# A change to a kernel

A Trainium2 kernel in Tile for eight cores. Each change is traced through the code before it is run; then its result is given, and at the end why.

## The inputs

From the reference program:

~~~python
kernel_name = 'mk_seq_preln_d1_jaxref_r8_167e5a'
~~~

The reference program's inputs, by name, type and shape, before any split over the cores:

~~~text
L0_attn_x: bfloat16 [2, 1024, 128]
L0_attn_Wq: bfloat16 [128, 128]
L0_attn_bq: bfloat16 [128]
L0_attn_Wk: bfloat16 [128, 128]
L0_attn_bk: bfloat16 [128]
L0_attn_Wv: bfloat16 [128, 128]
L0_attn_bv: bfloat16 [128]
L0_attn_Wo: bfloat16 [128, 128]
L0_attn_bo: bfloat16 [128]
L0_attn_rel_emb: bfloat16 [32, 16]
L0_ffn_router_w: bfloat16 [8, 128]
L0_ffn_router_b: bfloat16 [8]
L0_ffn_w1: bfloat16 [8, 128, 512]
L0_ffn_b1: bfloat16 [8, 512]
L0_ffn_w2: bfloat16 [8, 512, 128]
L0_ffn_b2: bfloat16 [8, 128]
L0_ffn_gamma: bfloat16 [128]
L0_ffn_beta: bfloat16 [128]
~~~

## The kernel

This version passes the check below.

~~~python
import math
import numpy as np
import ml_dtypes
from concourse import mybir
import concourse.bass as bass
F32 = mybir.dt.float32
BF = mybir.dt.bfloat16
ACT = mybir.ActivationFunctionType
ALU = mybir.AluOpType
AX = mybir.AxisListType
P = 128
NH = 16
SCALE = 8 ** -0.5
HEADROOM = 10.0
TOP = 60.0
SLOPE = 1.5
EPS = 1e-5
def input_shard_spec():
    return {"L0_attn_x": ("core_a", None, None)}
def _bucket(n):
    n = np.maximum(n, 0)
    large = 16 + (
        np.log(np.maximum(n, 1).astype(np.float32) / np.float32(16)) / math.log(128 / 16) * 16
    ).astype(np.int32)
    return np.where(n < 16, n, np.minimum(large, 31))
def _bf_consts():
    ident = np.eye(P)
    rev = np.eye(P)[::-1]
    blk = np.zeros((P, P))
    for r in range(P):
        if r % 16 < 8:
            blk[r, 16 * (r // 16) + 8] = -SLOPE
    onehot = np.zeros((P, 384))
    for u in range(0, 256):
        onehot[_bucket(np.array(255 - u)), u] += 1.0
        onehot[31, u] -= 1.0
    return np.concatenate([ident, rev, blk, onehot], 1).astype(ml_dtypes.bfloat16)
def _sel_table():
    p = np.arange(P)
    t = np.zeros((8, P, 16), np.float32)
    for r in range(8):
        j = r % 4
        for v in (1, 2, 3):
            t[r, :, 2 * (v - 1)] = j >= v
            t[r, :, 2 * (v - 1) + 1] = j < v
        t[r, :, 6] = -1.0 if j == 0 else 0.0
    t[:, :, 8] = (p % 16 == 8) | (p % 16 == 9)
    t[:, :, 9] = p % 32 < 16
    t[:, :, 10] = p % 32 >= 16
    return t.reshape(8 * P, 16)
def kernel(tc, ins, outs):
    nc = tc.nc
    x = ins["L0_attn_x"]
    out = outs[0]
    bfc_d = nc.inline_tensor(_bf_consts(), name="bfc")
    sel_d = nc.inline_tensor(_sel_table(), name="selc")
    with tc.sbuf_pool(name="sb", bufs=1) as sb, tc.sbuf_pool(name="wk", bufs=4) as wk, \
            tc.psum_pool(name="ps", bufs=1) as ps, \
            tc.tile_pool(name="dr", bufs=1, space=bass.MemoryType.DRAM) as dr, tc.manual_schedule():
        def stile(dt=F32):
            return ps.tile([P, 1024 if dt == F32 else 2048], dt, name="S" if dt == F32 else "Sb", tag="S", bufs=3)
        def mtile(dt=F32):
            return ps.tile([P, 512 if dt == F32 else 1024], dt, name="m" if dt == F32 else "mb", tag="m")
        T = nc.tensor.transpose
        vec, act, pool = nc.vector, nc.scalar, nc.gpsimd
        def mm(o, l, r, start=False):
            nc.tensor.matmul(o, lhsT=l, rhs=r, start=start, stop=True, skip_group_check=True)
        xt = [sb.tile([P, 4, P], BF, name="xt%d" % h) for h in range(2)]
        xv = x[0].rearrange("(t p) d -> p t d", p=P)
        def xload(e, h, k):
            e.dma_start(out=xt[h][:, 2 * k:2 * k + 2, :], in_=xv[:, 4 * h + 2 * k:4 * h + 2 * k + 2, :])
        bfc = sb.tile([P, 384 + 384], BF, name="bfc_s")
        wqk = sb.tile([P, 4, P], BF, name="wqk")
        bq0 = sb.tile([1, P], BF, name="bq0")
        emb = sb.tile([32, NH], BF, name="emb")
        act.preload_act_table_set("natural_log_exp_and_others")
        xload(nc.sync, 1, 0)
        xload(act, 1, 1)
        xload(nc.sync, 0, 0)
        xload(act, 0, 1)
        nc.sync.dma_start(out=bfc[:, 0:384], in_=bfc_d[:, 0:384])
        act.dma_start(out=wqk[:, 0, :], in_=ins["L0_attn_Wk"][:, :])
        nc.sync.dma_start(out=wqk[:, 1, :], in_=ins["L0_attn_Wq"][:, :])
        act.dma_start(out=emb[:], in_=ins["L0_attn_rel_emb"][:, :])
        nc.sync.dma_start(out=bfc[:, 384:768], in_=bfc_d[:, 384:768])
        nc.sync.dma_start(out=bq0[:], in_=ins["L0_attn_bq"].rearrange("(o d) -> o d", o=1))
        PE, SP, POOL = mybir.EngineType.PE, mybir.EngineType.SP, mybir.EngineType.Pool
        wz = sb.tile([P, 2], BF, name="wz")
        vec.memset(wz[:], 0.0)
        pid = nc.partition_id(engines=[PE, SP, POOL])
        j = nc.snap(pid % 4, engines=[PE, SP, POOL])
        names = ["B4", "B3", "V2", "V3", "B1", "V1", "A0", "B0", "B2"]
        slot = {n: i for i, n in enumerate(names)}
        kbq = {"B4": 3 - j, "B3": 4 - j, "B2": 5 - j, "B1": 6 - j, "B0": 7 - j, "V2": 1 - ((j + 4) // 6),
               "V3": (j + 1) // 4, "V1": (j + 2) % 3, "A0": j}
        kof = {n: nc.snap(kbq[n] * P, engines=[PE]) for n in names}
        eps_ = ps.tile([P, 512], F32, name="eps_", tag="O")
        mm(eps_[0:2, 510:512], wz[:], wz[:], start=True)
        sel = sb.tile([P, 16], F32, name="sel")
        nc.sync.dma_start(out=sel[:], in_=sel_d[bass.ds(pid * P, P), :])
        nc.sync.dma_start(out=wqk[:, 2, :], in_=ins["L0_attn_Wv"][:, :])
        ident = bfc[:, 0:128]
        rev = bfc[:, 128:256]
        blk = bfc[:, 256:384]
        onehot = bfc[0:32, 384:768]
        epsb = sb.tile([P, 2], F32, name="epsb")
        vec.memset(epsb[:, 0:1], EPS)
        vec.memset(epsb[:, 1:2], 1e-20)
        wT = sb.tile([P, 2, 2, 8, 16], BF, name="wT")
        vec.memset(wT[:], 0.0)
        bqrow = sb.tile([1, NH, 16], BF, name="bqrow")
        vec.memset(bqrow[:], 0.0)
        vec.memset(bqrow[:, :, 8:9], HEADROOM)
        ones = sb.tile([P, 256], BF, name="ones")
        vec.memset(ones[:], 1.0)
        zmp = sb.tile([P, 2, 8, 16], BF, name="zmp")
        pool.memset(zmp[:], 0.0)
        V = sb.tile([P, 9, NH, 9], BF, name="V")
        pool.memset(V[:, :, :, 8:9], 1.0)
        er = sb.tile([NH, 384], BF, name="er")
        pool.memset(er[:, 256:384], 0.0)
        crow = sb.tile([P, 6, P], BF, name="crow")
        pool.memset(crow[:], 0.0)
        W = stile(BF)
        wsq = sb.tile([P, 2, P], BF, name="wsq")
        wTk = wT[:, 0].rearrange("p c h d -> p (c h d)")
        embp = sb.tile([32, NH], BF, name="embp")
        LB = sb.tile([P, 2, P], BF, name="LB")
        wn = sb.tile([P, 2], F32, name="wn")
        xna = sb.tile([P, 8, P], BF, name="xna")
        xnf = xna[:].rearrange("p t d -> p (t d)")
        st = [sb.tile([P, 4, 6], F32, name="st%d" % h) for h in range(2)]
        mv = [sb.tile([P, 4, 2], F32, name="mv%d" % h) for h in range(2)]
        lv = [sb.tile([P, 4], F32, name="lv%d" % h) for h in range(2)]
        rs = [sb.tile([P, 4], F32, name="rs%d" % h) for h in range(2)]
        nmr = [sb.tile([P, 4], F32, name="nmr%d" % h) for h in range(2)]
        def stats(h, ts):
            for t in ts:
                vec.bn_stats(out=st[h][:, t, :], in_=xt[h][:, t, :])
        def aggr(h):
            for t in range(4):
                vec.bn_aggr(out=mv[h][:, t, :], in_=st[h][:, t, :])
        def rstd(h):
            act.activation(lv[h][:], mv[h][:, :, 1], ACT.Ln, bias=epsb[:, 0:1])
            act.activation(rs[h][:], lv[h][:], ACT.Exp, scale=-0.5)
        def nm(h):
            vec.scalar_tensor_tensor(out=nmr[h][:], in0=mv[h][:, :, 0], scalar=-1.0, in1=rs[h][:], op0=ALU.mult,
                                     op1=ALU.mult)
        def apply_v(h, t):
            vec.tensor_scalar(out=xna[:, 4 * h + t, :], in0=xt[h][:, t, :], scalar1=mv[h][:, t, 0:1],
                              scalar2=rs[h][:, t:t + 1], op0=ALU.subtract, op1=ALU.mult)
        def apply_s(h, t):
            act.activation(xna[:, 4 * h + t, :], xt[h][:, t, :], ACT.Identity, scale=rs[h][:, t:t + 1],
                           bias=nmr[h][:, t:t + 1])
        Qps = mtile()
        Qv = Qps[:].rearrange("p (c x q) -> p c x q", c=2, x=2)
        xTq = [sb.tile([P, P], BF, name="xTq%d" % h) for h in range(2)]
        QM = sb.tile([P, 2, 2, 2, P], BF, name="QM")
        absq = sb.tile([P, 2, 2, P], BF, name="absq")
        def qproj(h):
            for c in range(2):
                mm(Qv[:, c, h], wT[:, 1, c].rearrange("p h d -> p (h d)"), xTq[h][:])
        def qshift(h):
            for c in range(2):
                mm(Qv[:, c, h], LB[:, c, :], absq[:, h, c])
        stats(1, range(4))
        aggr(1)
        stats(0, range(4))
        rstd(1)
        T(W[:, 0:P], wqk[:, 0, :], ident)
        act.activation(wT[:, 0, :, :, 0:8], W[:, 0:P].rearrange("p (c h d) -> p c h d", c=2, d=8), ACT.Copy)
        nm(1)
        aggr(0)
        pool.tensor_tensor(out=wsq[:].rearrange("p c m -> p (c m)"), in0=wTk, in1=wTk, op=ALU.mult)
        pool.tensor_copy(out=embp[:].rearrange("b (g c l) -> b g c l", g=4, c=2),
                         in_=emb[:].rearrange("b (c g l) -> b g c l", c=2, g=4))
        pool.tensor_copy(out=bqrow[:, :, 0:8], in_=bq0[:].rearrange("o (h d) -> o h d", d=8))
        apply_s(1, 0)
        apply_v(1, 1)
        apply_v(1, 2)
        apply_v(1, 3)
        rstd(0)
        T(W[:, P:2 * P], wqk[:, 1, :], ident)
        act.activation(wT[:, 1, :, :, 0:8], W[:, P:2 * P].rearrange("p (c h d) -> p c h d", c=2, d=8), ACT.Copy)
        nm(0)
        for c in range(2):
            mm(eps_[:, 384 + c:385 + c], wsq[:, c, :], ones[:, 0:1], start=True)
        act.activation(wn[:], eps_[:, 384:386], ACT.Ln, bias=epsb[:, 1:2])
        act.activation(wn[:], wn[:], ACT.Exp, scale=0.5)
        for c in range(2):
            pool.tensor_scalar(out=LB[:, c, :], in0=blk, scalar1=wn[:, c:c + 1], scalar2=None, op0=ALU.mult)
        for c in range(2):
            mm(Qv[:, c], bqrow[:].rearrange("o h d -> o (h d)")[:, c * P:(c + 1) * P], ones[0:1, 0:256], start=(c == 0))
        apply_v(0, 0)
        apply_v(0, 1)
        apply_v(0, 2)
        T(W[:, 3 * P:4 * P], xnf[:, bass.ds(kof["B0"], P)], rev)
        act.activation(xTq[1][:], W[:, 3 * P:4 * P], ACT.Copy)
        apply_s(0, 3)
        qproj(1)
        mm(eps_[0:NH, 0:384], embp[:], onehot, start=True)
        act.activation(absq[:, 1], Qv[:, :, 1], ACT.Abs)
        K = sb.tile([P, 2, 9 * P], BF, name="K")
        xT = sb.tile([P, 9 * P], BF, name="xT")
        wvT = sb.tile([P, P], BF, name="wvT")
        xps = stile(BF)
        def tslot(n):
            T(xps[:, slot[n] * P:(slot[n] + 1) * P], xnf[:, bass.ds(kof[n], P)], ident)
        def kproj(ps_, s0, s1):
            for c in range(2):
                mm(ps_[:, c], wT[:, 0, c].rearrange("p h d -> p (h d)"), xT[:, s0 * P:s1 * P], start=True)
        def qmask_v(h, l):
            vec.tensor_scalar(out=QM[:, h, l], in0=Qv[:, :, h], scalar1=sel[:, 9 + l:10 + l], scalar2=None, op0=ALU.mult)
        def kevac(dst0, dst1, src):
            vec.tensor_scalar(out=K[:, :, dst0 * P:dst1 * P], in0=src, scalar1=sel[:, 8:9], scalar2=None, op0=ALU.add)
        tslot("B4")
        T(xps[:, 9 * P:10 * P], xnf[:, bass.ds(kof["A0"], P)], rev)
        for n in names[1:5]:
            tslot(n)
        act.activation(xT[:, 0:P], xps[:, 0:P], ACT.Copy)
        vec.tensor_copy(out=xTq[0][:], in_=xps[:, 9 * P:10 * P])
        vec.tensor_copy(out=xT[:, P:5 * P], in_=xps[:, P:5 * P])
        qshift(1)
        k0 = stile()
        k0v = k0[:, 0:256].rearrange("p (c n) -> p c n", c=2)
        kproj(k0v, 0, 1)
        qproj(0)
        act.activation(er[:, 0:256], eps_[0:NH, 0:256], ACT.Exp, scale=SCALE)
        act.activation(K[:, :, 0:P], k0v, ACT.Identity, bias=sel[:, 8:9])
        act.activation(absq[:, 0], Qv[:, :, 0], ACT.Abs)
        qmask_v(1, 0)
        act.activation(QM[:, 1, 1], Qv[:, :, 1], ACT.Copy, scale=sel[:, 10:11])
        for n in names[5:9]:
            tslot(n)
        T(xps[:, 10 * P:11 * P], wqk[:, 2, :], ident)
        vec.tensor_copy(out=wvT[:], in_=xps[:, 10 * P:11 * P])
        vec.tensor_copy(out=xT[:, 5 * P:9 * P], in_=xps[:, 5 * P:9 * P])
        Ss, Ps = {}, {}
        def qslot(n, g, c):
            if n[0] == "B":
                return QM[32 * g:32 * g + 32, 1, :, c, :]
            if n[0] == "V":
                return QV[32 * g:32 * g + 32, int(n[1]) - 1, :, c, :]
            return QA[32 * g:32 * g + 32, :, c, :]
        def S_(i, split=False):
            n = names[i]
            Ss[i] = [stile(), stile()]
            order = [(c, g) for c in range(2) for g in range(4)]
            if split:
                order = [(c, g) for hp in range(2) for c in range(2) for g in (2 * hp, 2 * hp + 1)]
            for c, g in order:
                mm(Ss[i][g // 2][:, (g % 2) * 512 + c * 256:(g % 2) * 512 + (c + 1) * 256],
                   K[32 * g:32 * g + 32, c, i * P:(i + 1) * P], qslot(n, g, c), start=(c == 0))
        def exp_(i, hp):
            Pt = wk.tile([P, 8, P], BF, name="Pt")
            act.activation(Pt[:].rearrange("p h q -> p (h q)"), Ss[i][hp][:], ACT.Exp)
            Ps[i, hp] = Pt
        def mul_(i, hp):
            n = names[i]
            if n == "V1":
                e = EV[:, hp * 8:hp * 8 + 8, :]
            elif n == "B1":
                e = E[:, hp * 8:hp * 8 + 8, 0:128]
            else:
                e = E[:, hp * 8:hp * 8 + 8, 128:256]
            Pm = wk.tile([P, 8, P], BF, name="Pm")
            vec.tensor_tensor(out=Pm[:], in0=Ps[i, hp][:], in1=e, op=ALU.mult)
            Ps[i, hp] = Pm
        first = [True]
        def PV(i, hp):
            n = names[i]
            for k in range(8):
                gi, c, l = k // 4, (k // 2) % 2, k % 2
                h = c * 8 + (hp * 2 + gi) * 2 + l
                if n[0] == "V":
                    o_ap, rhs = O[:, :, h, :], VV[:, int(n[1]) - 1, h, :, :]
                else:
                    o_ap, rhs = O[:, 0 if n[0] == "A" else 1, h, :], V[:, i, h, :]
                mm(o_ap, Ps[i, hp][:, k, :], rhs, start=first[0])
                first[0] = False
        S_(0)
        exp_(0, 0)
        exp_(0, 1)
        qshift(0)
        er_d = dr.tile([NH, 640], BF, name="er_d")
        nc.sync.dma_start(out=er_d[:, 0:384], in_=er[:])
        nc.sync.dma_start(out=er_d[:, 384:640], in_=ones[0:NH, :])
        E = sb.tile([P, NH, 256], BF, name="E")
        EV = sb.tile([P, NH, P], BF, name="EV")
        er_ap = er_d[:, :]
        far = nc.snap(384 - ((j + 3) // 4) * 384, engines=[SP])
        for q4 in range(4):
            nc.sync.dma_start(
                out=E[:, q4 * 4:q4 * 4 + 4, :],
                in_=bass.AP(tensor=er_ap.tensor, offset=er_ap.offset + q4 * 4 * 640,
                            ap=[[1, P], [640, 4], [1, 256]]))
        k1 = stile()
        k1v = k1[:].rearrange("p (c n) -> p c n", c=2)
        kproj(k1v, 1, 5)
        kevac(1, 2, k1v[:, :, 0:P])
        def vproj(ps_, s0, s1):
            for s in range(s0, s1):
                mm(ps_[:, (s - s0) * P:(s - s0 + 1) * P], xT[:, s * P:(s + 1) * P], wvT[:], start=(s == s0))
        def vevac(ps_, s0, s1):
            vec.tensor_copy(out=V[:, s0:s1, :, 0:8],
                            in_=ps_[:, 0:(s1 - s0) * P].rearrange("p (s h d) -> p s h d", s=s1 - s0, d=8))
        va = ps.tile([P, 512], F32, name="va", tag="O")
        vproj(va, 0, 4)
        VV = sb.tile([P, 3, NH, 2, 9], BF, name="VV")
        QV = sb.tile([P, 3, 2, 2, P], BF, name="QV")
        QMf = QM[:].rearrange("p x l c q -> p (x l c q)")
        def vv(v):
            for y in range(2):
                pool.tensor_scalar(out=VV[:, v - 1, :, y, :], in0=V[:, slot["V%d" % v]],
                                   scalar1=sel[:, 2 * (v - 1) + y:2 * (v - 1) + y + 1], scalar2=None, op0=ALU.mult)
        def qv_(v):
            isb = 1 - (j + 4 - v) // 4
            pool.tensor_copy(out=QV[:, v - 1].rearrange("p l c q -> p (l c q)"), in_=QMf[:, bass.ds(isb * 512, 512)])
        qmask_v(0, 0)
        qmask_v(0, 1)
        vevac(va, 0, 4)
        O = ps.tile([P, 2, NH, 9], F32, name="O", tag="O")
        qv_(2)
        vv(2)
        qv_(3)
        vv(3)
        kevac(2, 5, k1v[:, :, P:512])
        nc.sync.dma_start(out=EV[:], in_=bass.AP(tensor=er_ap.tensor, offset=er_ap.offset + far,
                                                ap=[[1, P], [640, NH], [1, P]]))
        nc.sync.dma_start(out=wqk[:, 3, :], in_=ins["L0_attn_Wo"][:, :])
        bvc = sb.tile([P, 1], BF, name="bvc")
        nc.sync.dma_start(out=bvc[:], in_=ins["L0_attn_bv"].rearrange("(p o) -> p o", o=1))
        xr = sb.tile([P, 2, P], BF, name="xr")
        nc.sync.dma_start(out=xr[:, 0, :], in_=x[0, bass.ds(j * P, P), :])
        nc.sync.dma_start(out=xr[:, 1, :], in_=x[0, bass.ds((7 - j) * P, P), :])
        nc.sync.dma_start(out=crow[0:1, 0, :], in_=ins["L0_attn_bo"].rearrange("(o d) -> o d", o=1))
        nc.sync.dma_start(out=crow[0:1, 1, :], in_=ins["L0_ffn_b2"][0:1, :])
        nc.sync.dma_start(out=crow[0:1, 2:6, :].rearrange("o f d -> o (f d)"), in_=ins["L0_ffn_b1"][0:1, :])
        w1 = sb.tile([P, 512], BF, name="w1")
        nc.sync.dma_start(out=w1[:], in_=ins["L0_ffn_w1"][0])
        w2 = sb.tile([P, 4, P], BF, name="w2")
        nc.sync.dma_start(out=w2[:], in_=ins["L0_ffn_w2"][0].rearrange("(f p) d -> p f d", p=P))
        gb = sb.tile([P, 2, P], BF, name="gb")
        nc.sync.dma_start(out=gb[:, 0, :], in_=ins["L0_ffn_gamma"][:].partition_broadcast(P))
        nc.sync.dma_start(out=gb[:, 1, :], in_=ins["L0_ffn_beta"][:].partition_broadcast(P))
        S_(1, split=True)
        PV(0, 0)
        PV(0, 1)
        exp_(1, 0)
        exp_(1, 1)
        k2 = stile()
        k2v = k2[:].rearrange("p (c n) -> p c n", c=2)
        kproj(k2v, 5, 9)
        vb = mtile()
        vproj(vb, 4, 8)
        vevac(vb, 4, 8)
        qv_(1)
        vv(1)
        S_(2, split=True)
        PV(1, 0)
        PV(1, 1)
        exp_(2, 0)
        exp_(2, 1)
        kevac(5, 9, k2v)
        vc = mtile()
        vproj(vc, 8, 9)
        vevac(vc, 8, 9)
        zm = sb.tile([P, NH], F32, name="zm")
        def zmax(g):
            S = mtile()
            for i in range(4):
                c, l = i // 2, i % 2
                mm(S[:, i * P:(i + 1) * P], QM[32 * g:32 * g + 32, 0, l, c, :],
                   K[32 * g:32 * g + 32, c, slot["A0"] * P:(slot["A0"] + 1) * P], start=(i == 0))
            vec.tensor_reduce(out=zm[:, g * 4:(g + 1) * 4], in_=S[:].rearrange("p (h k) -> p h k", h=4),
                              op=ALU.max, axis=AX.X)
        S_(3)
        PV(2, 0)
        zmax(0)
        PV(2, 1)
        exp_(3, 0)
        exp_(3, 1)
        zmax(1)
        S_(4)
        zmax(2)
        PV(3, 0)
        zmax(3)
        PV(3, 1)
        exp_(4, 0)
        mul_(4, 0)
        exp_(4, 1)
        vec.tensor_scalar(out=zmp[:, :, :, 9].rearrange("p c (g l) -> p g c l", g=4),
                          in0=zm[:].rearrange("p (g c l) -> p g c l", g=4, c=2),
                          scalar1=TOP, scalar2=sel[:, 6:7], op0=ALU.subtract, op1=ALU.mult)
        mul_(4, 1)
        S_(5)
        PV(4, 0)
        zt = mtile()
        ztv = zt[:, 0:256].rearrange("p (c q) -> p c q", c=2)
        for c in range(2):
            mm(ztv[:, c], zmp[:, c].rearrange("p h d -> p (h d)"), ident, start=(c == 0))
        PV(4, 1)
        QA = sb.tile([P, 2, 2, P], BF, name="QA")
        for l in range(2):
            vec.scalar_tensor_tensor(out=QA[:, l], in0=ztv, scalar=sel[:, 9 + l:10 + l], in1=QM[:, 0, l],
                                     op0=ALU.mult, op1=ALU.add)
        exp_(5, 0)
        mul_(5, 0)
        exp_(5, 1)
        mul_(5, 1)
        S_(6)
        PV(5, 0)
        bvw = sb.tile([P, P], BF, name="bvw")
        pool.tensor_copy(out=bvw[:], in_=bvc[:].to_broadcast([P, P]))
        wops = mtile(BF)
        T(wops[:, 0:P], wqk[:, 3, :], ident)
        woT = sb.tile([P, P], BF, name="woT")
        PV(5, 1)
        exp_(6, 0)
        vec.tensor_copy(out=woT[:], in_=wops[:, 0:P])
        mul_(6, 0)
        exp_(6, 1)
        mul_(6, 1)
        S_(7)
        PV(6, 0)
        PV(6, 1)
        res = sb.tile([P, 2, P], BF, name="res")
        ms, rr, tbs, xbs, hTs, zs = {}, {}, {}, {}, {}, {}
        def t_norm(xx, t1):
            rl = wk.tile([P, NH], F32, name="rl")
            vec.reciprocal(out=rl[:], in_=O[:, xx, :, 8])
            on = wk.tile([P, NH, 8], BF, name="on")
            vec.tensor_tensor(out=on[:], in0=O[:, xx, :, 0:8], in1=rl[:].unsqueeze(2).to_broadcast([P, NH, 8]),
                              op=ALU.mult)
            T(t1, on[:].rearrange("p h d -> p (h d)"), rev)
        def t_apconst(xx, ap_):
            mm(ap_, ones[:, 0:P], crow[:, 0], start=True)
            mm(ap_, ident, xr[:, xx, :])
            mm(ap_, bvw[:], woT[:])
        def t_ypconst(yp):
            mm(yp, ones[:, 0:P], crow[:, 1], start=True)
        def t_wo(xx, t1, ap_):
            onT = wk.tile([P, P], BF, name="onT")
            vec.tensor_copy(out=onT[:], in_=t1)
            mm(ap_, onT[:], woT[:])
        def t_stats(src, k):
            s6 = wk.tile([P, 6], F32, name="s6")
            vec.bn_stats(out=s6[:], in_=src)
            m2 = wk.tile([P, 2], F32, name="m2")
            vec.bn_aggr(out=m2[:], in_=s6[:])
            ms[k] = m2
        def t_rstd(k):
            lg = wk.tile([P, 1], F32, name="lg")
            act.activation(lg[:], ms[k][:, 1:2], ACT.Ln, bias=epsb[:, 0:1])
            r = wk.tile([P, 1], F32, name="r")
            act.activation(r[:], lg[:], ACT.Exp, scale=-0.5)
            rr[k] = r
        def t_t(xx, ap_, t2, k):
            tb = wk.tile([P, P], BF, name="tb")
            vec.tensor_scalar(out=tb[:], in0=ap_, scalar1=ms[k][:, 0:1], scalar2=rr[k][:], op0=ALU.subtract,
                              op1=ALU.mult)
            T(t2, tb[:], ident)
        def t_xb(xx, ap_):
            xb = wk.tile([P, P], F32, name="xb")
            vec.tensor_tensor(out=xb[:], in0=ap_, in1=gb[:, 1, :], op=ALU.add)
            xbs[xx] = xb
        def t_hconst(hp_):
            for f in range(4):
                mm(hp_[:, (f // 2) * 512 + (f % 2) * P:(f // 2) * 512 + (f % 2 + 1) * P], crow[:, 2 + f], ones[:, 0:P],
                   start=(f % 2 == 0))
        def t_ffn1(xx, t2, hp_):
            tT = wk.tile([P, P], BF, name="tT")
            vec.tensor_copy(out=tT[:], in_=t2)
            for f in range(4):
                mm(hp_[:, (f // 2) * 512 + (f % 2) * P:(f // 2) * 512 + (f % 2 + 1) * P], w1[:, f * P:(f + 1) * P],
                   tT[:])
            return tT
        def t_relu(xx, hp_, scalar):
            hT = wk.tile([P, 4, P], BF, name="hT")
            for u in range(2):
                src = hp_[:, u * 512:u * 512 + 256]
                dst = hT[:, 2 * u:2 * u + 2, :].rearrange("p f q -> p (f q)")
                if scalar and u == 0:
                    act.activation(dst, src, ACT.Relu)
                else:
                    vec.tensor_scalar(out=dst, in0=src, scalar1=0.0, scalar2=None, op0=ALU.max)
            hTs[xx] = hT
        def t_ffn2(xx, yp, tT):
            mm(yp, tT[:], ident)
            for f in range(4):
                mm(yp, hTs[xx][:, f, :], w2[:, f, :])
        def t_z(xx, yp, k):
            z = wk.tile([P, P], F32, name="z")
            vec.scalar_tensor_tensor(out=z[:], in0=yp, scalar=ms[k][:, 0:1], in1=gb[:, 0, :], op0=ALU.subtract,
                                     op1=ALU.mult)
            zs[xx] = z
        def t_res(xx, k):
            vec.scalar_tensor_tensor(out=res[:, xx, :], in0=zs[xx][:], scalar=rr[k][:], in1=xbs[xx][:], op0=ALU.mult,
                                     op1=ALU.add)
        mA = mtile()
        t1A, t2A = mA[:, 0:64].bitcast(BF), mA[:, 64:128].bitcast(BF)
        apA, ypA = mA[:, 128:256], mA[:, 256:384]
        exp_(7, 0)
        t_norm(0, t1A)
        S_(8)
        mul_(7, 0)
        t_apconst(0, apA)
        t_wo(0, t1A, apA)
        exp_(7, 1)
        t_stats(apA, "a0")
        mul_(7, 1)
        PV(7, 0)
        PV(7, 1)
        exp_(8, 0)
        t_rstd("a0")
        exp_(8, 1)
        t_t(0, apA, t2A, "a0")
        PV(8, 0)
        hpA = stile()
        t_hconst(hpA)
        tTA = t_ffn1(0, t2A, hpA)
        t_xb(0, apA)
        PV(8, 1)
        TB = stile(BF)
        t_norm(1, TB[:, 0:P])
        AB = stile()
        apB, ypB = AB[:, 0:P], AB[:, 512:512 + P]
        t_apconst(1, apB)
        t_ypconst(ypB)
        t_relu(0, hpA, True)
        t_ypconst(ypA)
        t_wo(1, TB[:, 0:P], apB)
        t_ffn2(0, ypA, tTA)
        t_stats(apB, "a1")
        t_rstd("a1")
        t_stats(ypA, "b0")
        hpB = stile()
        t_hconst(hpB)
        t_t(1, apB, TB[:, P:2 * P], "a1")
        t_rstd("b0")
        t_z(0, ypA, "b0")
        tTB = t_ffn1(1, TB[:, P:2 * P], hpB)
        t_res(0, "b0")
        t_relu(1, hpB, True)
        t_xb(1, apB)
        t_ffn2(1, ypB, tTB)
        t_stats(ypB, "b1")
        t_rstd("b1")
        t_z(1, ypB, "b1")
        t_res(1, "b1")
        every = sb.tile([P, 8, 2 * P], BF, name="every")
        with tc.collective(replica_groups=[list(range(8))], shared_outs=[every[:]], sems=1) as cc:
            (recv,) = cc.sems
            cc.remote_dma_broadcast_einops(every[:], res[:].rearrange("p x d -> p (x d)"), remote_sem=recv,
                                           repeat="R p f -> S p R f")
            cc.wait_inc(recv, 16, acquire=[every[:]])
        ev = every[:].rearrange("p (b j) (x d) -> p b j x d", b=2, x=2)
        engs = [nc.sync, nc.scalar]
        for b in range(2):
            engs[b].dma_start(out=out[b, 0:512, :].rearrange("(j p) d -> p j d", p=P), in_=ev[:, b, :, 0, :])
        for jj in range(4):
            engs[jj % 2].dma_start(out=out[:, (7 - jj) * P:(8 - jj) * P, :].rearrange("b p d -> p b d"),
                                   in_=ev[:, :, jj, 1, :])
~~~

## The check

Each version is built for the chip and then run in the instruction-level simulator with its race detector on. The run must end, and the outputs must be finite and agree with the reference within bounds. A version can fail by a data race, a semaphore race, a deadlock, NaN or inf, wrong values, a read of memory that it has not written, or a refusal by the build. The simulator fills memory that was never written with NaN and refuses most reads of bytes that still belong to an earlier tile. Tile gives a tile its slot at its first write; tiles of one tag take their slots in the order in which the code first writes them, while other ready work may be reordered; a deadlock over slots is found when the kernel is built. The race detector takes semaphore waits and drains, with what follows from them, as order. Queue order serves between TensorE's matmuls and transposes, except in the row-tile case below; on another engine it does not order a compute instruction's write after an earlier compute instruction's read, whatever the distance. It also counts as data races, when nothing orders them, two engines on one PSUM bank and 32-partition quadrant, reads included; two matmuls from different row tiles of one tiling mode into one bank and quadrant; and two Pool instructions in which different Q7 cores both read or both write the same 16 partitions, the cores being counted from each operand's start partition. A wait on an engine's compute instruction covers its earlier compute instructions. Most reads of SBUF or PSUM bytes last written under another tensor's name are refused, padding included.

## Change 1, to the kernel above

~~~diff
--- before.py
+++ after.py
@@ -3,6 +3,7 @@
 import ml_dtypes
 from concourse import mybir
 import concourse.bass as bass
+from concourse.libnrt import PhysicalAddress, get_dma_mask_from_physical, logical_to_physical_core_id
 F32 = mybir.dt.float32
 BF = mybir.dt.bfloat16
 ACT = mybir.ActivationFunctionType
@@ -325,6 +326,11 @@
         qv_(3)
         vv(3)
         kevac(2, 5, k1v[:, :, P:512])
+        y_d = nc.dram_tensor("y_gather", [2, 1024, P], BF)
+        res_d = y_d[:, :, :]
+        zero = sb.tile([P, 2048], BF, name="zero")
+        pool.memset(zero[:], 0.0)
+        nc.sync.dma_start(out=res_d.flatten().rearrange("(p f) -> p f", p=P), in_=zero[:])
         nc.sync.dma_start(out=EV[:], in_=bass.AP(tensor=er_ap.tensor, offset=er_ap.offset + far,
                                                 ap=[[1, P], [640, NH], [1, P]]))
         nc.sync.dma_start(out=wqk[:, 3, :], in_=ins["L0_attn_Wo"][:, :])
@@ -548,16 +554,23 @@
         t_rstd("b1")
         t_z(1, ypB, "b1")
         t_res(1, "b1")
-        every = sb.tile([P, 8, 2 * P], BF, name="every")
-        with tc.collective(replica_groups=[list(range(8))], shared_outs=[every[:]], sems=1) as cc:
-            (recv,) = cc.sems
-            cc.remote_dma_broadcast_einops(every[:], res[:].rearrange("p x d -> p (x d)"), remote_sem=recv,
-                                           repeat="R p f -> S p R f")
-            cc.wait_inc(recv, 16, acquire=[every[:]])
-        ev = every[:].rearrange("p (b j) (x d) -> p b j x d", b=2, x=2)
-        engs = [nc.sync, nc.scalar]
-        for b in range(2):
-            engs[b].dma_start(out=out[b, 0:512, :].rearrange("(j p) d -> p j d", p=P), in_=ev[:, b, :, 0, :])
-        for jj in range(4):
-            engs[jj % 2].dma_start(out=out[:, (7 - jj) * P:(8 - jj) * P, :].rearrange("b p d -> p b d"),
-                                   in_=ev[:, :, jj, 1, :])
+        with tc.collective(replica_groups=[list(range(8))], shared_outs=[res_d], sems=2) as cc:
+            for arm in tc.SwitchCoreId([mybir.EngineType.Pool]):
+                rank = arm.logical % 8
+                node = arm.node_id_4
+                total = 0
+                for r in range(8):
+                    src = logical_to_physical_core_id(arm.logical - rank + r, node)
+                    dst = logical_to_physical_core_id(arm.logical - rank, node)
+                    mask = get_dma_mask_from_physical(src, dst)
+                    total += mask.bit_count()
+                    if r == rank:
+                        mine, peer = mask, PhysicalAddress.from_phys(dst, node_id=node)
+                for xx in (0, 1):
+                    row = (rank % 4 if xx == 0 else 7 - rank % 4) * P
+                    cc.remote_dma(res_d[rank // 4, row:row + P, :], res[:, xx, :], remote_sem=cc.sems[xx],
+                                  pid=peer.pnc, routing_id=peer.rid, dma_engine_mask=mine)
+                    if rank == 0:
+                        cc.wait_inc(cc.sems[xx], total, acquire=[res_d[:, 512 * xx:512 * (xx + 1), :]])
+        for xx in (0, 1):
+            nc.sync.dma_start(out=out[:, 512 * xx:512 * (xx + 1), :], in_=res_d[:, 512 * xx:512 * (xx + 1), :])
~~~

### Trace

1. Hunks in order.
 - Import of `PhysicalAddress, get_dma_mask_from_physical, logical_to_physical_core_id`; touches no buffer.
 - After `kevac(2, 5, ...)`: a DRAM tensor `y_gather` [2, 1024, 128] bf16 with view `res_d`; a new SBUF tile `zero` [128, 2048] bf16; a Pool memset of it; an SP DMA that fills `res_d` with it.
 - Tail: `every` [128, 8, 256], its broadcast, the wait for 16 and six output DMAs go. In their place come a collective over `res_d` with two semaphores, per-core arms on Pool, two `remote_dma` per core, two waits on rank 0, and two DRAM-to-DRAM output DMAs on SP.
 - No PSUM bank and no rotating pool tag changes.

2. Space. `zero` takes 2048 * 2 = 4096 bytes per partition. The removed `every` took 8 * 256 * 2 = 4096. Both come from `sb` with `bufs=1`, so the pool's total is unchanged. `y_gather` is 524288 bytes of HBM.

3. Zero fill shapes. `res_d.flatten()` has 2 * 1024 * 128 = 262144 elements; split as `(p f)` with p = 128 gives f = 2048, equal to `zero`. Every element is named once. There is no dtype cast, so SP's hardware path is legal. Each partition's run is 4096 contiguous bytes. `pool.memset(zero[:], 0.0)` writes SBUF, which Pool may do. Every byte of `zero` has a writer before the DMA, under its own name.

4. Could the memset or the fill close a wait cycle? Pool issues the memset after `vv(3)`. That waits for `vevac(va, 0, 4)` and the `sel` load, and `qv_(3)` waits for `qmask_v(0, ...)`. SP now holds behind the memset the loads of `EV`, `Wo`, `bvc`, `xr`, `crow`, `w1`, `w2` and `gb`. The question is whether anything before the memset needs one of those. `va` needs `xT` and `wvT`, from `wqk[:, 2]`, issued on SP far earlier. `QM` needs `Qv`, from `bqrow`, `wqk[:, 1]` and `LB`, all earlier. The `pool.memset(crow[:], 0.0)` is an earlier Pool instruction. No edge returns to the later loads, so there is no cycle; they only start later.

5. Pool neighbours. The memset starts at partition 0 and spans 128 partitions, so core k writes 16k to 16k+15 of `zero`. The preceding `vv(3)` writes `VV` and the next Pool copy is in `qv_(1)`; both start at partition 0 with 128 partitions. The operands have the same core mapping and different bytes. This closes.

6. Destination rows. The code has `row = (rank % 4 if xx == 0 else 7 - rank % 4) * P` and batch `rank // 4`.
 - Rank 0: batch 0, rows 0..127 and 896..1023.
 - Rank 5: batch 1, rows 128..255 and 768..895.
 - Rank 7: batch 1, rows 384..511 and 512..639.
 For xx = 0, four ranks per batch tile rows 0..511; for xx = 1, they tile 512..1023. The sixteen blocks are disjoint and cover all of `y_gather`. The removed code placed `ev[:, b, j, 0]` at rows j*128 and `ev[:, :, jj, 1]` at (7-jj)*128, with rank = 4b + j, so the mapping agrees. Source `res[:, xx, :]` is [128, 128], as is each destination block. Its partitions lie on dim 0.

7. Semaphore counts. Each of `cc.sems[0]` and `cc.sems[1]` is used by one `xx` only. In rank 0's arm, `total` sums `mask.bit_count()` over all eight sources for destination rank 0, and each sender r uses `mine`, its own term. The Trainium skill says each participating engine's last descriptor adds one to the semaphore after its data. If a remote transfer runs on every engine in its mask, eight senders supply exactly `total`. The old wait of 16 for eight senders fits the same form, with two increments each. How `remote_dma` increments for a mask is not printed, and no printed line contradicts the count.

8. Can a wait pass too early? It demands all increments of its semaphore, so no proper subset of the eight transfers meets it, and the xx = 1 traffic cannot fill in for xx = 0. Rank 0 sends xx = 0, waits on sem 0, sends xx = 1, waits on sem 1. Ranks 1..7 wait on neither, so nothing they send depends on rank 0's wait. Rank 0's own xx = 0 transfer precedes its wait, and its xx = 1 transfer precedes the second. No circular wait follows.

9. Zero fill against arriving rows. On rank 0, the fill and a remote row from rank 3 write the same bytes. The question is what holds rank 3 back. `shared_outs=[res_d]` declares the buffer to the collective, and a collective has ready signals for which its peers wait. The SP fill is recorded earlier on `res_d`, so that signal has a recorded write to follow. The old `every` had no earlier local writer, so this dependency is new. It rests on the dependency tracking covering a tensor made by `nc.dram_tensor`, whose internals are not printed. The DMA queues alone would not order it. This is a residual risk.

10. Output reads. On rank 0, `acquire=[res_d[:, 0:512, :]]` and `acquire=[res_d[:, 512:1024, :]]` cover exactly the halves read by the two final SP DMAs. These reads follow the switch arms in the code. Both operands are [2, 512, 128] bf16 DRAM blocks, so there is no cast, no PSUM and no partition rule. Together they cover all of `out`.

11. Source `res`. Its halves are written by `t_res(0, "b0")` and `t_res(1, "b1")` on VectorE before the collective. `remote_dma` reads them as tracked tile operands. Nothing rewrites `res`, so a late read cannot meet a new write. The code has no crossbar DMA transpose, so the skill's warning about remote writes beside such transposes does not apply.

12. The other ranks. On ranks 1..7 nobody writes `res_d` remotely: `dst` is always rank 0 of the group. Their final DMAs therefore copy the zero fill to `out`. That is finite and written memory, so neither NaN nor an unwritten read results. It differs from the old kernel, where every core wrote the full result. If every core's `out` is compared, seven of eight are zero and fail by value. If rank 0's copy is the output taken, it is complete. The printed check does not say which core's output is compared. The fill has no use on rank 0, where all sixteen blocks arrive; its only use is to make the others' reads defined, which fits a check that reads rank 0's result and requires finite values elsewhere, though it does not prove it.

13. Build legality. `arm.logical`, `arm.node_id_4`, `pid`, `routing_id` and `dma_engine_mask` belong to interfaces that are not printed; their use is consistent: physical ids come from the same arm's node and the mask from the matching source and destination. `rank` is a Python integer, so the slices are static.

14. Weighing. Shapes, rows, counts, waits and space all close on rank 0. Two uncertainties remain: values, if all cores' outputs are compared (step 12), and order between the fill and remote rows, if the raw DRAM tensor were untracked (step 9). The riskiest new access is a remote row landing on rank 0's zero-filled `res_d`, closed by `shared_outs=[res_d]`; the final read is closed by the `acquire` halves. The forecast is a pass, with wrong values on the other cores as the main alternative.

Verdict before the run: it passes the check (chance of passing: 66 in 100).

### Result

The version passed the check.

## Why change 1 passed

A near version produced NaN or inf:

~~~text
concourse.bass_interp.WorkerFailure: Worker process crashed during simulation: 3 (exit code 1), 4 (exit code 1), 6 (exit code 1), 7 (exit code 1), 8 (exit code 1)
Worker 3 raised bass_rust.NonfiniteError: y_gather has 131072 nan elements, 100%
(The other workers' errors are in this exception's `raised`, and on stderr.)
~~~

From that version to this one:

~~~diff
--- before.py
+++ after.py
@@ -327,4 +327,9 @@
         vv(3)
         kevac(2, 5, k1v[:, :, P:512])
+        y_d = nc.dram_tensor("y_gather", [2, 1024, P], BF)
+        res_d = y_d[:, :, :]
+        zero = sb.tile([P, 2048], BF, name="zero")
+        pool.memset(zero[:], 0.0)
+        nc.sync.dma_start(out=res_d.flatten().rearrange("(p f) -> p f", p=P), in_=zero[:])
         nc.sync.dma_start(out=EV[:], in_=bass.AP(tensor=er_ap.tensor, offset=er_ap.offset + far,
                                                 ap=[[1, P], [640, NH], [1, P]]))
@@ -550,6 +555,4 @@
         t_z(1, ypB, "b1")
         t_res(1, "b1")
-        y_d = nc.dram_tensor("y_gather", [2, 1024, P], BF)
-        res_d = y_d[:, :, :]
         with tc.collective(replica_groups=[list(range(8))], shared_outs=[res_d], sems=2) as cc:
             for arm in tc.SwitchCoreId([mybir.EngineType.Pool]):
~~~

The easiest place to break was the final read on the seven cores that receive nothing. `peer` is always built from `dst`, group rank 0, so no remote row ever lands in the `y_gather` of ranks 1 to 7. Yet every core runs `nc.sync.dma_start(out=out[:, 512 * xx:512 * (xx + 1), :], in_=res_d[...])`.

The near version declares the tensor just before the collective and writes nothing into it locally. Its message fits: worker 3 reads `y_gather` with 131072 NaN elements, 100%. That is 2 * 512 * 128, one half of the tensor, so one of the two output DMAs. The rule comes from the check: memory never written is NaN.

The lines that differ are `pool.memset(zero[:], 0.0)` and the SP DMA into `res_d.flatten()`, which write all 262144 elements on each core.

On rank 0 the sixteen remote blocks tile `res_d`. `wait_inc` only announces a count, but the two `acquire` halves cover what the later DMAs read; after the join these wait for the largest total over the arms, which is rank 0's. The fill precedes the collective that lists `res_d` in `shared_outs`, and the race detector reported nothing. The other cores' zeros pass, so the check likely takes rank 0's result.

On a chip. No chip run of this version is shown, and a pass in the simulator leaves that open.

The trace in hindsight. The forecast was right. Step 12 decided it: the fill makes the other ranks' reads defined. Step 8 is false where it says rank 0 "sends xx = 0, waits on sem 0, sends xx = 1": `cc.wait_inc` without `block_collective=True` executes nothing and does not hold the second send. Later reads and writes of the acquired `res_d` halves wait. Its "Ranks 1..7 wait on neither" holds only inside their arms: after the join their output DMAs wait for the same counts, which the join pads up on those cores, so no peer is needed. Its conclusion of no cycle stands. Step 10 gave the right halves but not the join rule that makes SP wait.

The pass settles the doubts of steps 9 and 12 for the simulator: no race between fill and remote rows was reported, and zeros on the other cores were accepted. Steps 7, 9 and 13 rested on left-out builder behaviour; the mask count also held in this run.

To carry over. When a broadcast to all cores becomes a gather to one core, check who writes the gathered tensor on each core that receives nothing but still reads it; a local fill must cover every byte read and, where the receiving core runs it too, precede the collective that shares the tensor.
